# A change to a kernel

A Trainium2 kernel in Tile for eight cores. Each change is traced through the code before it is run; then its result is given, and at the end why.

## The inputs

From the reference program:

~~~python
kernel_name = 'mk_prb_d1_jaxref_r4_f2f730'
~~~

The reference program's inputs, by name, type and shape, before any split over the cores:

~~~text
L0_attn_x: bfloat16 [16, 512, 256]
L0_attn_Wq: bfloat16 [256, 256]
L0_attn_Wk: bfloat16 [256, 256]
L0_attn_Wv: bfloat16 [256, 256]
L0_attn_Wo: bfloat16 [256, 256]
L0_ffn_router_w: bfloat16 [32, 256]
L0_ffn_router_bias: bfloat16 [32]
L0_ffn_gate_w: bfloat16 [32, 128, 256]
L0_ffn_up_w: bfloat16 [32, 128, 256]
L0_ffn_down_w: bfloat16 [32, 256, 128]
L0_ffn_sgate_w: bfloat16 [512, 256]
L0_ffn_sup_w: bfloat16 [512, 256]
L0_ffn_sdown_w: bfloat16 [256, 512]
~~~

## The kernel

This version passes the check below.

~~~python
import math
from contextlib import ExitStack
from concourse import mybir, bass
from concourse.libnrt import ArmIdentity, get_dma_mask_from_physical
BF = mybir.dt.bfloat16
F32 = mybir.dt.float32
I32 = mybir.dt.int32
U32 = mybir.dt.uint32
U16 = mybir.dt.uint16
F16 = mybir.dt.float16
A = mybir.ActivationFunctionType
OP = mybir.AluOpType
AX = mybir.AxisListType
GRP = [list(range(8))]
def input_shard_spec():
    return {"L0_attn_x": (("core_a", "core_b", "hbm"), None, None)}
def kernel(tc, ins, outs):
    nc = tc.nc
    out = outs[0]
    x_d = ins["L0_attn_x"][:, :, :].rearrange("b t d -> (b t) d")
    w_d = {k: ins["L0_" + k] for k in ("attn_Wq", "attn_Wk", "attn_Wv", "attn_Wo", "ffn_router_w", "ffn_router_bias",
                                       "ffn_gate_w", "ffn_up_w", "ffn_down_w", "ffn_sgate_w", "ffn_sup_w", "ffn_sdown_w")}
    with tc.sbuf_pool(name="c", bufs=1) as cp, tc.sbuf_pool(name="w", bufs=2) as wp:
        xt = cp.tile([128, 8, 256], BF, name="xt")
        for b in range(2):
            nc.sync.dma_start(out=xt[:, 4 * b:4 * b + 4, :], in_=x_d[512 * b:512 * b + 512, :].rearrange("(j p) d -> p j d", p=128))
        def load_n(eng, name, src, c, tag=None):
            t = (wp.tile([128, c, src.shape[1]], BF, name=name, tag=tag, bufs=14) if tag else
                 cp.tile([128, c, src.shape[1]], BF, name=name))
            eng.dma_start(out=t[:], in_=src.rearrange("(c p) d -> p c d", p=128))
            return t
        rw = cp.tile([32, 256], BF, name="rw")
        nc.sync.dma_start(out=rw[:], in_=w_d["ffn_router_w"][:, :])
        rb = cp.tile([128, 32], BF, name="rb")
        nc.sync.dma_start(out=rb[:], in_=w_d["ffn_router_bias"][:].partition_broadcast(128))
        wkN = load_n(nc.scalar, "wkN", w_d["attn_Wk"][:, :], 2)
        wqN = load_n(nc.scalar, "wqN", w_d["attn_Wq"][:, :], 2)
        wvN = load_n(nc.scalar, "wvN", w_d["attn_Wv"][:, :], 2)
        dum = cp.tile([128, 1], F32, name="dum")
        nc.vector.memset(dum[:], 0.0)
        nc.scalar.activation(dum[:], dum[:], A.Sin)
        xT = wp.tile([128, 2, 1024], BF, name="xT", tag="xo", bufs=1)
        for c in range(2):
            nc.sync.dma_start_transpose(out=xT[:, c, :], in_=x_d[:, c * 128:(c + 1) * 128])
        gT = cp.tile([128, 2, 4096], BF, name="gT")
        uT = cp.tile([128, 2, 4096], BF, name="uT")
        dT = cp.tile([128, 1, 8192], BF, name="dT")
        g_d = w_d["ffn_gate_w"][:, :, :].rearrange("e h d -> (e h) d")
        u_d = w_d["ffn_up_w"][:, :, :].rearrange("e h d -> (e h) d")
        d_d = w_d["ffn_down_w"][:, :, :].rearrange("e d h -> (e d) h")
        for o in range(4):
            for (t, src) in ((gT, g_d), (uT, u_d)):
                for c in range(2):
                    nc.sync.dma_start_transpose(out=t[:, c, 1024 * o:1024 * o + 1024], in_=src[1024 * o:1024 * o + 1024, c * 128:(c + 1) * 128])
            for c in range(2):
                r = 2048 * o + 1024 * c
                nc.sync.dma_start_transpose(out=dT[:, 0, r:r + 1024], in_=d_d[r:r + 1024, :])
        sgN = load_n(nc.sync, "sgN", w_d["ffn_sgate_w"][:, :], 4, "xg")
        suN = load_n(nc.sync, "suN", w_d["ffn_sup_w"][:, :], 4, "xg")
        sdN = load_n(nc.sync, "sdN", w_d["ffn_sdown_w"][:, :], 2, "xg")
        woN = load_n(nc.sync, "woN", w_d["attn_Wo"][:, :], 2)
        z = cp.tile([128, 128], BF, name="z")
        nc.vector.memset(z[:], 0.0)
        ident = cp.tile([128, 128], BF, name="ident")
        nc.gpsimd.affine_select(out=ident[:], in_=z[:], pattern=[[-1, 128]], compare_op=OP.not_equal, fill=1.0,
                                base=0, channel_multiplier=1)
        pi = cp.tile([128, 2], I32, name="pi")
        nc.gpsimd.iota(pi[:, 0:1], pattern=[[0, 1]], base=0, channel_multiplier=1)
        ti = wp.tile([128, 512], I32, name="ti", tag="y")
        nc.gpsimd.iota(ti[:], pattern=[[1, 512]], base=0, channel_multiplier=0)
        ones = cp.tile([128, 128], BF, name="ones")
        nc.vector.memset(ones[:], 1.0)
        cmask = cp.tile([128, 128], BF, name="cmask")
        nc.gpsimd.affine_select(out=cmask[:], in_=ones[:], pattern=[[1, 128]], compare_op=OP.is_ge, fill=0.0,
                                base=0, channel_multiplier=-1)
        onh = cp.tile([128, 128], F16, name="onh")
        nc.vector.memset(onh[:], 1.0)
        tri = cp.tile([128, 128], F16, name="tri")
        nc.gpsimd.affine_select(out=tri[:], in_=onh[:], pattern=[[1, 128]], compare_op=OP.is_gt, fill=0.0,
                                base=0, channel_multiplier=-1)
        pm = cp.tile([128, 2], I32, name="pm")
        nc.vector.tensor_scalar(out=pm[:, 0:1], in0=pi[:, 0:1], scalar1=7, scalar2=None, op0=OP.bitwise_and)
        nc.vector.tensor_scalar(out=pm[:, 1:2], in0=pi[:, 0:1], scalar1=16, scalar2=None, op0=OP.bitwise_and)
        pf = cp.tile([128, 4], F32, name="pf")
        nc.vector.tensor_scalar(out=pf[:, 0:1], in0=pm[:, 0:1], scalar1=-0.125, scalar2=None, op0=OP.mult)
        nc.vector.tensor_scalar(out=pf[:, 1:2], in0=pm[:, 1:2], scalar1=-0.25 / 16, scalar2=0.25,
                                op0=OP.mult, op1=OP.add)
        nc.vector.memset(pf[:, 2:3], 10000.0)
        ve = cp.tile([128, 8], F32, name="ve")
        mh = cp.tile([128, 4], F32, name="mh")
        nc.vector.memset(mh[:], -0.5)
        nc.gpsimd.tensor_tensor(out=pf[:, 3:4], in0=pf[:, 2:3], in1=pf[:, 0:1], op=OP.pow)
        nc.vector.tensor_scalar(out=pf[:, 3:4], in0=pf[:, 3:4], scalar1=1.0 / (2 * math.pi), scalar2=None, op0=OP.mult)
        ang = wp.tile([128, 512], F32, name="ang", tag="y")
        nc.vector.tensor_scalar(out=ang[:], in0=ti[:], scalar1=pf[:, 3:4], scalar2=pf[:, 1:2], op0=OP.mult, op1=OP.add)
        cs = cp.tile([128, 512], F32, name="cs")
        nc.vector.tensor_scalar(out=cs[:], in0=ang[:], scalar1=12582912.0, scalar2=None, op0=OP.add)
        const_last = nc.vector.scalar_tensor_tensor(out=ang[:], in0=cs[:], scalar=12582912.0, in1=ang[:], op0=OP.subtract, op1=OP.subtract)
        id2i = cp.tile([128, 16], I32, name="id2i")
        nc.gpsimd.iota(id2i[:], pattern=[[256, 4], [0, 4]], base=0, channel_multiplier=2)
        id2 = cp.tile([128, 16], F16, name="id2")
        nc.vector.tensor_copy(out=id2[:], in_=id2i[:])
        iorep = cp.tile([128, 128, 16], F16, name="iorep")
        m16a = cp.tile([128, 8], F16, name="m16a")
        m16 = cp.tile([128, 8], F16, name="m16")
        s16 = cp.tile([128, 8, 16], F16, name="s16")
        s16r = cp.tile([128, 16], F32, name="s16r")
        fold = cp.tile([128, 4, 2, 16], BF, name="fold")
        i4 = ident[:].rearrange("p (a b c) -> p a b c", a=4, b=2)
        foldm = fold[:].rearrange("p a b c -> p (a b c)")
        wqE = cp.tile([128, 2, 512], BF, name="wqE")
        wkE = cp.tile([128, 2, 512], BF, name="wkE")
        wvT = cp.tile([128, 2, 256], BF, name="wvT")
        woT = cp.tile([128, 2, 256], BF, name="woT")
        sgT = cp.tile([128, 2, 512], BF, name="sgT")
        suT = cp.tile([128, 2, 512], BF, name="suT")
        sdT = cp.tile([128, 4, 256], BF, name="sdT")
        rwT = cp.tile([128, 2, 32], BF, name="rwT")
        xn = cp.tile([128, 8, 256], BF, name="xn")
        xnT = cp.tile([128, 2, 512, 2], BF, name="xnT")
        vaug = cp.tile([128, 8, 16, 17], BF, name="vaug")
        res = xn
        acc = cp.tile([128, 8, 256], F32, name="acc")
        st = cp.tile([128, 8, 6], F32, name="st")
        mv = cp.tile([128, 8, 2], F32, name="mv")
        rstd = cp.tile([128, 8], F32, name="rstd")
        nmr = cp.tile([128, 8], F32, name="nmr")
        idx = cp.tile([128, 2, 32, 8], U16, name="idx")
        swr = cp.tile([128, 32], F32, name="swr")
        rbf = cp.tile([128, 32], F32, name="rbf")
        sli = cp.tile([128, 8, 4], I32, name="sli")
        dg = cp.tile([128, 8, 128, 4], BF, name="dg")
        RL = cp.tile([128, 2, 4, 4, 4], F32, name="RL")
        with tc.psum_pool(name="pS", bufs=2) as pS, tc.psum_pool(name="pY", bufs=1) as pY, tc.psum_pool(name="pO", bufs=1) as pO, \
                tc.tile_pool(name="dr", bufs=1, space=bass.MemoryType.DRAM) as dr, ExitStack() as stk:
            gu_cm = ExitStack()
            pM = gu_cm.enter_context(tc.psum_pool(name="pM", bufs=2))
            yd = [dr.tile([4096, 256], BF, name="yd%d" % b) for b in range(2)]
            dve_last = [None]
            rts = {}
            s4s = {}
            pool_last = [None]
            def layernorm(b):
                js = slice(4 * b, 4 * b + 4)
                for j in range(4 * b, 4 * b + 4):
                    nc.vector.bn_stats(out=st[:, j, :], in_=xt[:, j, :])
                    nc.vector.bn_aggr(out=mv[:, j, :], in_=st[:, j, :])
                nc.vector.tensor_scalar(out=ve[:, js], in0=mv[:, js, 1], scalar1=1e-5, scalar2=None, op0=OP.add)
                pool_last[0] = nc.gpsimd.tensor_tensor(out=rstd[:, js], in0=ve[:, js], in1=mh[:, 0:4], op=OP.pow)
                nc.vector.scalar_tensor_tensor(out=nmr[:, js], in0=mv[:, js, 0], scalar=-1.0, in1=rstd[:, js], op0=OP.mult, op1=OP.mult)
            def PP(b):
                return pY
            def TG(b):
                return "y"
            def normalize(b):
                for j in range(4 * b, 4 * b + 4):
                    (nc.gpsimd if b else nc.vector).tensor_scalar(out=xn[:, j, :], in0=xt[:, j, :], scalar1=rstd[:, j:j + 1], scalar2=nmr[:, j:j + 1],
                                            op0=OP.mult, op1=OP.add)
                for kt in range(2):
                    pt = (pY if b else pS).tile([128, 4, 128], BF, name="pt", tag="y" if b else "s")
                    for j in range(4):
                        nc.tensor.transpose(pt[:, j, :], xn[:, 4 * b + j, kt * 128:(kt + 1) * 128], ident[:])
                    if True:
                        nc.scalar.activation(xnT[:, b, :, kt], pt[:].rearrange("p j t -> p (j t)"), A.Copy)
            def load_router():
                pt = pY.tile([128, 2, 32], BF, name="ptr", tag="y")
                for kt in range(2):
                    nc.tensor.transpose(pt[:, kt, :], rw[:, kt * 128:(kt + 1) * 128], ident[0:32, 0:32])
                nc.vector.tensor_copy(out=rwT[:], in_=pt[:])
                ps = pY.tile([128, 32], F32, name="psr", tag="y")
                for kt in range(2):
                    nc.tensor.matmul(ps[:], lhsT=ones[:], rhs=rwT[:, kt, :], start=kt == 0, stop=kt == 1)
                nc.vector.tensor_copy(out=swr[:], in_=ps[:])
                nc.vector.tensor_copy(out=rbf[:], in_=rb[:])
            def wtrans(src, nr, nk, pool, tag):
                pt = pool.tile([128, nk, nr * 128], BF, name="ptw", tag=tag)
                for k in range(nk):
                    for r in range(nr):
                        nc.tensor.transpose(pt[:, k, r * 128:r * 128 + 128], src[:, r, k * 128:k * 128 + 128], ident[:])
                return pt
            def ext(src, dst):
                pt = wtrans(src, 2, 2, pS, "s")
                v = pt[:].rearrange("p k (h i) -> p (k h) i", h=16)
                d = dst[:].rearrange("p k (h i) -> p (k h) i", h=16)
                nc.scalar.activation(d[:, :, 0:16], v[:, :, :], A.Copy)
                nc.scalar.activation(d[:, :, 16:24], v[:, :, 8:16], A.Copy, scale=-1.0)
                nc.scalar.activation(d[:, :, 24:32], v[:, :, 0:8], A.Copy)
            def wcopy(src, dst, nr, nk, pool, tag):
                pt = wtrans(src, nr, nk, pool, tag)
                nc.scalar.activation(dst[:], pt[:], A.Copy)
            def route(b, mid=None):
                js = slice(4 * b, 4 * b + 4)
                def bj(t):
                    return t.unsqueeze(1).to_broadcast([128, 4, 32])
                def be(t):
                    return t.unsqueeze(2).to_broadcast([128, 4, 32])
                pr = PP(b).tile([128, 4, 32], F32, name="pr", tag=TG(b))
                for j in range(4):
                    for kt in range(2):
                        nc.tensor.matmul(pr[:, j, :], lhsT=xT[:, kt, (4 * b + j) * 128:(4 * b + j + 1) * 128], rhs=rwT[:, kt, :],
                                         start=kt == 0, stop=kt == 1)
                t1 = wp.tile([128, 4, 32], F32, name="t1")
                lg = wp.tile([128, 4, 32], F32, name="lg")
                nc.vector.tensor_tensor(out=t1[:], in0=bj(swr[:]), in1=be(nmr[:, js]), op=OP.mult)
                nc.vector.tensor_tensor(out=t1[:], in0=t1[:], in1=bj(rbf[:]), op=OP.add)
                nc.vector.tensor_tensor(out=lg[:], in0=pr[:], in1=be(rstd[:, js]), op=OP.mult)
                nc.vector.tensor_tensor(out=lg[:], in0=lg[:], in1=t1[:], op=OP.add)
                mx = wp.tile([128, 4], F32, name="mx")
                nc.vector.tensor_reduce(out=mx[:], in_=lg[:], axis=AX.X, op=OP.max)
                lgl = nc.vector.tensor_tensor(out=lg[:], in0=lg[:], in1=be(mx[:]), op=OP.subtract)
                ex = wp.tile([128, 4, 32], F32, name="ex")
                nc.scalar.activation(ex[:], lg[:], A.Exp)
                if mid is not None:
                    with tc.issue_after(lgl.ins):
                        mid()
                v8 = wp.tile([128, 4, 8], F32, name="v8")
                i8x = wp.tile([128, 4, 8], U32, name="i8x")
                for j in range(4):
                    nc.vector.max(out=v8[:, j, :], in_=ex[:, j, :])
                for j in range(4):
                    nc.vector.max_index(out=i8x[:, j, :], in_max=v8[:, j, :], in_values=ex[:, j, :])
                ek = wp.tile([128, 4, 4], F16, name="ek")
                nc.vector.tensor_copy(out=ek[:], in_=i8x[:, :, 0:4])
                ohe = wp.tile([128, 32, 16], F16, name="ohe")
                nc.vector.tensor_tensor(out=ohe[:], in0=iorep[:, 0:32, :],
                                        in1=ek[:].rearrange("p j k -> p (j k)").unsqueeze(1).to_broadcast([128, 32, 16]), op=OP.is_equal)
                mk2 = wp.tile([128, 32, 4, 2], F16, name="mk2")
                o4 = ohe[:].rearrange("p e (j k) -> p e j k", j=4)
                nc.vector.tensor_tensor(out=mk2[:], in0=o4[:, :, :, 0:2], in1=o4[:, :, :, 2:4], op=OP.add)
                msk = wp.tile([128, 32, 4], F16, name="msk")
                nc.vector.tensor_tensor(out=msk[:], in0=mk2[:, :, :, 0], in1=mk2[:, :, :, 1], op=OP.add)
                prk = PP(b).tile([128, 4, 32], F32, name="prk", tag=TG(b))
                for jj in range(4):
                    for j2 in range(jj + 1):
                        nc.tensor.matmul(prk[:, jj, :], lhsT=tri[:] if j2 == jj else onh[:], rhs=msk[:, :, j2],
                                         start=j2 == 0, stop=j2 == jj)
                ohid = wp.tile([128, 32, 16], F16, name="ohid")
                nc.vector.tensor_tensor(out=ohid[:], in0=ohe[:], in1=id2[:].unsqueeze(1).to_broadcast([128, 32, 16]), op=OP.mult)
                rk1 = wp.tile([128, 32, 4, 4], F16, name="rk1")
                nc.vector.tensor_tensor(out=rk1[:], in0=ohe[:].rearrange("p e (j k) -> p e j k", j=4),
                                        in1=prk[:].rearrange("p j e -> p e j").unsqueeze(3).to_broadcast([128, 32, 4, 4]), op=OP.mult)
                rk = wp.tile([128, 16], F32, name="rk")
                nc.vector.tensor_reduce(out=rk[:], in_=rk1[:].rearrange("p e j k -> p (j k) e"), axis=AX.X, op=OP.add)
                rkh = wp.tile([128, 16], F16, name="rkh")
                nc.vector.tensor_copy(out=rkh[:], in_=rk[:])
                ohc = wp.tile([128, 128, 16], F16, name="ohc", tag="hs")
                nc.vector.tensor_tensor(out=ohc[:], in0=iorep[:], in1=rkh[:].unsqueeze(1).to_broadcast([128, 128, 16]), op=OP.is_equal)
                plt = PP(b).tile([128, 32], F32, name="plt", tag=TG(b))
                for jk in range(16):
                    nc.tensor.matmul(plt[:], lhsT=ohc[:, :, jk], rhs=ohid[:, :, jk], start=jk == 0, stop=jk == 15)
                lm = wp.tile([128, 8, 32], F16, name="lm")
                nc.vector.tensor_tensor(out=lm[:], in0=plt[:].unsqueeze(1).to_broadcast([128, 8, 32]),
                                        in1=m16[:].unsqueeze(2).to_broadcast([128, 8, 32]), op=OP.mult)
                pix = PP(b).tile([128, 8, 32], F32, name="pix", tag=TG(b))
                nc.tensor.matmul(pix[:].rearrange("p a e -> p (a e)"), lhsT=s16[:].rearrange("p a c -> p (a c)"),
                                 rhs=lm[:].rearrange("p a e -> p (a e)"), start=True, stop=True)
                dve_last[0] = nc.vector.tensor_copy(out=idx[:, b].rearrange("p e a -> p a e"), in_=pix[:])
                sl = wp.tile([128, 16], F32, name="sl")
                nc.vector.scalar_tensor_tensor(out=sl[:], in0=ek[:].rearrange("p j k -> p (j k)"), scalar=128.0, in1=rk[:], op0=OP.mult, op1=OP.add)
                nc.vector.tensor_scalar(out=sli[:, js, :], in0=sl[:].rearrange("p (j k) -> p j k", j=4), scalar1=4095.0, scalar2=None, op0=OP.min)
                rts[b] = (ex, v8, msk, rk)
                return ex, v8, ek, rk
            def route_tail(b, ex, v8, ek, rk):
                js = slice(4 * b, 4 * b + 4)
                zz = wp.tile([128, 4], F32, name="zz")
                nc.vector.tensor_reduce(out=zz[:], in_=ex[:], axis=AX.X, op=OP.add)
                s4 = wp.tile([128, 4], F32, name="s4")
                nc.vector.tensor_reduce(out=s4[:], in_=v8[:, :, 0:4], axis=AX.X, op=OP.add)
                nc.vector.scalar_tensor_tensor(out=s4[:], in0=zz[:], scalar=1e-12, in1=s4[:], op0=OP.mult, op1=OP.max)
                nc.vector.reciprocal(out=s4[:], in_=s4[:])
                s4s[b] = s4
                wk = wp.tile([128, 4, 4], BF, name="wk")
                nc.vector.tensor_tensor(out=wk[:], in0=v8[:, :, 0:4], in1=s4[:].unsqueeze(2).to_broadcast([128, 4, 4]), op=OP.mult)
                for j in range(4):
                    nc.vector.tensor_tensor(out=dg[:, 4 * b + j], in0=idrep[:], in1=wk[:, j, :].unsqueeze(1).to_broadcast([128, 128, 4]), op=OP.mult)
            def vproj(b):
                pv = pS.tile([128, 4, 256], F32, name="pv", tag="s")
                for j in range(4):
                    for kt in range(2):
                        nc.tensor.matmul(pv[:, j, :], lhsT=xnT[:, b, j * 128:j * 128 + 128, kt],
                                         rhs=wvT[:, kt, :], start=kt == 0, stop=kt == 1)
                nc.scalar.activation(vaug[:, 4 * b:4 * b + 4, :, 0:16], pv[:].rearrange("p j (h i) -> p j h i", h=16), A.Copy)
            act_last = [None]
            cnt = [0]
            def swiglu(o, p, n):
                th = wp.tile([128, 256], BF, name="th", bufs=3)
                act_last[0] = nc.scalar.activation(th[:, 0:n], p[:, 0, 0:n], A.Silu)
                nc.vector.tensor_tensor(out=o, in0=th[:, 0:n], in1=p[:, 1, 0:n], op=OP.mult)
            def moe(b, fill):
                pend = []
                def down():
                    q, e2, hh, py, y = pend.pop(0)
                    for ee in range(2):
                        e = 4 * q + 2 * e2 + ee
                        nc.tensor.matmul(py[:, 2 * e2 + ee, :], lhsT=hh[:, ee * 128:ee * 128 + 128], rhs=dT[:, 0, e * 256:e * 256 + 256],
                                         start=True, stop=True)
                    if e2 == 0:
                        nc.scalar.activation(y[:, 0:2, :], py[:, 0:2, :], A.Copy)
                    else:
                        nc.vector.tensor_copy(out=y[:, 2:4, :], in_=py[:, 2:4, :])
                        nc.sync.dma_start(out=yd[b][512 * q:512 * q + 512, :].rearrange("(e c) d -> c e d", e=4), in_=y[:])
                for q in range(8):
                    xg = wp.tile([128, 512, 2], BF, name="xg", bufs=14)
                    nc.gpsimd.indirect_copy(xg[:], xnT[:, b], idx[:, b, 4 * q:4 * q + 4, :].rearrange("p e a -> p (e a)"),
                                            i_know_this_is_slow=True)
                    y = wp.tile([128, 4, 256], BF, name="y")
                    py = pS.tile([128, 4, 256], F32, name="py", tag="s")
                    for e2 in range(2):
                        p = pM.tile([128, 2, 256], F32, name="gu", tag="gu")
                        for (s, w) in ((0, gT), (1, uT)):
                            for ee in range(2):
                                e4 = 2 * e2 + ee
                                e = 4 * q + e4
                                for kt in range(2):
                                    nc.tensor.matmul(p[:, s, ee * 128:ee * 128 + 128], lhsT=w[:, kt, e * 128:e * 128 + 128],
                                                     rhs=xg[:, e4 * 128:e4 * 128 + 128, kt], start=kt == 0, stop=kt == 1)
                        hh = wp.tile([128, 256], BF, name="hh", bufs=3)
                        swiglu(hh[:], p, 256)
                        pend.append((q, e2, hh, py, y))
                        if len(pend) > 1:
                            down()
                        fill(2 * q + e2)
                down()
            qs, ks = {}, {}
            def qk(b, g, src=None):
                gs = slice(g * 128, (g + 1) * 128) if isinstance(g, int) else bass.ds(g * 128, 128)
                if src is not None:
                    pk = pY.tile([128, 512], F32, name="pk", tag="y")[:]
                    pq = pO.tile([128, 512], F32, name="pq", tag="o")[:]
                elif b == 0:
                    pk = pM.tile([128, 512], F32, name="pk", tag="gu")[:]
                    pq = pM.tile([128, 512], F32, name="pq", tag="gu")[:]
                else:
                    p = pS.tile([128, 2, 512], F32, name="pqk", tag="s")
                    pk, pq = p[:, 0, :], p[:, 1, :]
                for (p, w) in ((pk, wkE), (pq, wqE)):
                    for kt in range(2):
                        nc.tensor.matmul(p, lhsT=w[:, kt, gs], rhs=xnT[:, b, :, kt] if src is None else src[:, :, kt], start=kt == 0, stop=kt == 1)
                kc = wp.tile([128, 512], BF, name="kc")
                qs[b, str(g)] = wp.tile([128, 512], BF, name="qs", tag="qs" if src is None else "xg", bufs=4 if src is None else 14)
                ks[b, str(g)] = wp.tile([128, 512], BF, name="ks", tag="ks" if src is None else "xg", bufs=4 if src is None else 14)
                nc.vector.tensor_tensor(out=kc[:], in0=pk, in1=cs[:], op=OP.mult)
                nc.vector.tensor_tensor(out=qs[b, str(g)][:], in0=pq, in1=cs[:], op=OP.mult)
                p2 = pO.tile([128, 512], F32, name="pk2", tag="o")
                nc.tensor.matmul(p2[:], lhsT=foldm, rhs=kc[:], start=True, stop=True)
                nc.scalar.activation(ks[b, str(g)][:], p2[:], A.Copy)
                return qs[b, str(g)], ks[b, str(g)]
            Es = {}
            eo = [0, 512, 1024, 896]
            def score_steps(b, g):
                k_, q_ = ks[b, str(g)], qs[b, str(g)]
                steps = []
                def score(dst, h, j):
                    nc.tensor.matmul(dst, lhsT=k_[32 * h:32 * h + 32, 128 * j:128 * j + 128],
                                     rhs=q_[32 * h:32 * h + 32, 128 * j:512], start=True, stop=True)
                def step(js, n, hp):
                    box = []
                    def mm():
                        cnt[0] += 1
                        if b and cnt[0] % 3 == 2:
                            ps = p3.tile([128, 2, 512], F32, name="ps", tag="s3")
                        else:
                            ps = pS.tile([128, 2, 512], F32, name="ps", tag="s")
                        box.append(ps)
                        o = 0
                        for j in js:
                            for h2 in range(2):
                                score(ps[:, h2, o:o + 512 - 128 * j], 2 * hp + h2, j)
                            o += 512 - 128 * j
                    def ex():
                        if (b, g) not in Es:
                            Es[b, g] = wp.tile([128, 4, 1280], BF, name="E")
                        E = Es[b, g]
                        act_last[0] = nc.scalar.activation(E[:, 2 * hp:2 * hp + 2, eo[js[0]]:eo[js[0]] + n], box[0][:, :, 0:n], A.Exp, scale=0.25)
                    return mm, ex
                for js, n in (((0,), 512), ((1, 3), 512), ((2,), 256)):
                    for hp in range(2):
                        steps.append(step(js, n, hp))
                return steps
            def masks(b, g):
                E = Es[b, g]
                for j in range(4):
                    nc.vector.tensor_tensor(out=E[:, :, eo[j]:eo[j] + 128], in0=E[:, :, eo[j]:eo[j] + 128],
                                            in1=cmask[:].unsqueeze(1).to_broadcast([128, 4, 128]), op=OP.mult)
            def scores(b, g, steps=None, done=0):
                steps = score_steps(b, g) if steps is None else steps
                for n, (mm, ex) in enumerate(steps):
                    if n >= done:
                        mm()
                    ex()
                masks(b, g)
            def pv_group(b, g):
                E = Es[b, g]
                po = pO.tile([128, 4, 4, 17], F32, name="po", tag="o")
                for i in range(4):
                    for h in range(4):
                        for j in range(i + 1):
                            c0 = eo[j] + 128 * (i - j)
                            nc.tensor.matmul(po[:, i, h, :], lhsT=E[:, h, c0:c0 + 128],
                                             rhs=vaug[:, 4 * b + j, 4 * g + h, :], start=j == 0, stop=j == i)
                rl = RL[:, b, g]
                nc.vector.reciprocal(out=rl, in_=po[:, :, :, 16])
                nc.vector.tensor_tensor(out=osb[:, b, :, 4 * g:4 * g + 4, :], in0=po[:, :, :, 0:16],
                                        in1=rl.unsqueeze(3).to_broadcast([128, 4, 4, 16]), op=OP.mult)
            def shared_tile(b, hs, n):
                c, h = n // 2, n % 2
                p = (pO if n % 2 else pY).tile([128, 2, 256], F32, name="gus", tag="o" if n % 2 else "y")
                for (s, w) in ((0, sgT), (1, suT)):
                    for kt in range(2):
                        nc.tensor.matmul(p[:, s, :], lhsT=w[:, kt, c * 128:c * 128 + 128],
                                         rhs=xnT[:, b, h * 256:h * 256 + 256, kt], start=kt == 0, stop=kt == 1)
                swiglu(hs[:, c, h * 256:h * 256 + 256], p, 256)
            def base(b, hs, yks=None, tiles=range(4)):
                for i in tiles:
                    pc = pY.tile([128, 256], F32, name="pc", tag="y")
                    ts = slice(i * 128, i * 128 + 128)
                    mm = [(hs[:, c, ts], sdT[:, c, :]) for c in range(4)]
                    if yks is not None:
                        mm += [(dg[:, 4 * b + i, :, k], yks[i][:, k, :]) for k in range(4)]
                    for n, (l, r) in enumerate(mm):
                        nc.tensor.matmul(pc[:], lhsT=l, rhs=r, start=n == 0, stop=n == len(mm) - 1)
                    nc.vector.tensor_tensor(out=acc[:, 4 * b + i, :], in0=pc[:], in1=xt[:, 4 * b + i, :], op=OP.add)
            oTs = {}
            def out_t(b, kt):
                if kt == 0:
                    oTs[b] = wp.tile([128, 2, 512], BF, name="oT", bufs=1)
                pt = pO.tile([128, 4, 128], BF, name="pt", tag="o")
                for i in range(4):
                    nc.tensor.transpose(pt[:, i, :], osb[:, b, i, 8 * kt:8 * kt + 8, :], ident[:])
                nc.vector.tensor_copy(out=oTs[b][:, kt, :], in_=pt[:].rearrange("p j t -> p (j t)"))
            def proj(b):
                oT = oTs[b]
                for i in range(0, 4, 2):
                    pf2 = (pY if i else pO).tile([128, 2, 256], F32, name="pf2", tag="y" if i else "o")
                    for ii in range(2):
                        ts = slice((i + ii) * 128, (i + ii) * 128 + 128)
                        for kt in range(2):
                            nc.tensor.matmul(pf2[:, ii, :], lhsT=oT[:, kt, ts], rhs=woT[:, kt, :], start=kt == 0, stop=kt == 1)
                    nc.vector.tensor_tensor(out=res[:, 4 * b + i:4 * b + i + 2, :], in0=pf2[:], in1=acc[:, 4 * b + i:4 * b + i + 2, :], op=OP.add)
            def final(b):
                out_t(b, 0)
                out_t(b, 1)
                proj(b)
            def all_set(v, n):
                cn = wp.tile([128, 1], F32, name="cn")
                nc.vector.tensor_reduce(out=cn[:], in_=v, axis=AX.X, op=OP.add)
                cb = wp.tile([128, 1], BF, name="cb")
                nc.vector.tensor_copy(out=cb[:], in_=cn[:])
                pg = pY.tile([1, 1], F32, name="pg", tag="y")
                nc.tensor.matmul(pg[:], lhsT=cb[:], rhs=ones[:, 0:1], start=True, stop=True)
                ci = wp.tile([1, 1], I32, name="ci")
                nc.vector.tensor_scalar(out=ci[:], in0=pg[:], scalar1=128.0 * n - 0.5, scalar2=None, op0=OP.is_ge)
                return nc.values_load(ci[:], min_val=0, max_val=1)
            def guard(b):
                ck = wp.tile([128, 80], F32, name="ck")
                rl = RL[:, b].rearrange("p g i h -> p (g i h)")
                nc.vector.tensor_scalar(out=ck[:, 64:80], in0=rts[b][3][:], scalar1=127.5, scalar2=None, op0=OP.is_lt)
                nc.vector.tensor_scalar(out=ck[:, 0:64], in0=rl, scalar1=1e-25, scalar2=None, op0=OP.is_ge)
                nc.vector.scalar_tensor_tensor(out=ck[:, 0:64], in0=rl, scalar=1e25, in1=ck[:, 0:64], op0=OP.is_le, op1=OP.mult)
                return all_set(ck[:], 80), ck
            def fallback(b, hs, ck):
                wd = wp.tile([128, 4, 32], F32, name="wd", bufs=1)
                ex, v8, msk, rk = rts[b]
                nc.vector.tensor_tensor(out=wd[:], in0=ex[:], in1=msk[:].rearrange("p e j -> p j e"), op=OP.mult)
                nc.vector.tensor_tensor(out=wd[:], in0=wd[:], in1=s4s[b][:].unsqueeze(2).to_broadcast([128, 4, 32]), op=OP.mult)
                base(b, hs)
                with tc.If(all_set(ck[:, 0:64], 64) < 1, preferred_fallthrough_block=False):
                    kio = wp.tile([128, 512], I32, name="kio", tag="xg", bufs=14)
                    nc.gpsimd.iota(kio[:], pattern=[[1, 512]], base=0, channel_multiplier=0)
                    kif = wp.tile([128, 512], F32, name="kif", tag="xg", bufs=14)
                    nc.vector.tensor_copy(out=kif[:], in_=kio[:])
                    thi = wp.tile([128, 4], I32, name="thi", bufs=1)
                    nc.gpsimd.iota(thi[:], pattern=[[128, 4]], base=0, channel_multiplier=1)
                    thr = wp.tile([128, 4], F32, name="thr", bufs=1)
                    nc.vector.tensor_copy(out=thr[:], in_=thi[:])
                    with tc.For_i(0, 4) as g:
                        q_, k_ = qk(b, g, xnT[:, b])
                        vg = wp.tile([128, 4, 4, 17], BF, name="vg", tag="th", bufs=3)
                        nc.vector.tensor_copy(out=vg[:], in_=vaug[:, 4 * b:4 * b + 4, bass.ds(g * 4, 4), :])
                        with tc.For_i(0, 4) as i:
                            neg = wp.tile([128, 512], F32, name="neg", tag="xg", bufs=14)
                            nc.vector.tensor_scalar(out=neg[:], in0=kif[:], scalar1=thr[:, bass.ds(i, 1)], scalar2=-1e30, op0=OP.is_gt, op1=OP.mult)
                            qi = wp.tile([128, 128], BF, name="qi", tag="th", bufs=3)
                            nc.vector.tensor_copy(out=qi[:], in_=q_[:, bass.ds(i * 128, 128)])
                            og = wp.tile([128, 4, 16], BF, name="og", tag="th", bufs=3)
                            for h in range(4):
                                hs = slice(32 * h, 32 * h + 32)
                                ps = pO.tile([128, 512], F32, name="ps", tag="o")
                                nc.tensor.matmul(ps[:], lhsT=qi[hs, :], rhs=k_[hs, :], start=True, stop=True)
                                sm = wp.tile([128, 512], F32, name="sm", tag="y")
                                nc.vector.tensor_tensor(out=sm[:], in0=ps[:], in1=neg[:], op=OP.add)
                                mx = wp.tile([128, 1], F32, name="amx")
                                nc.vector.tensor_reduce(out=mx[:], in_=sm[:], axis=AX.X, op=OP.max)
                                nm = wp.tile([128, 1], F32, name="anm")
                                nc.gpsimd.tensor_scalar(out=nm[:], in0=mx[:], scalar1=-0.25, scalar2=None, op0=OP.mult)
                                P = wp.tile([128, 512], BF, name="P", tag="hh", bufs=3)
                                nc.scalar.activation(P[:], sm[:], A.Exp, bias=nm[:], scale=0.25)
                                pt = pY.tile([128, 4, 128], BF, name="pt", tag="y")
                                for j in range(4):
                                    nc.tensor.transpose(pt[:, j, :], P[:, 128 * j:128 * j + 128], ident[:])
                                PT = wp.tile([128, 4, 128], BF, name="PT", tag="hh", bufs=3)
                                nc.scalar.activation(PT[:], pt[:], A.Copy)
                                po = pO.tile([128, 17], F32, name="po", tag="o")
                                for j in range(4):
                                    nc.tensor.matmul(po[:], lhsT=PT[:, j, :], rhs=vg[:, j, h, :], start=j == 0, stop=j == 3)
                                rl = wp.tile([128, 1], F32, name="arl")
                                nc.vector.reciprocal(out=rl[:], in_=po[:, 16:17])
                                nc.scalar.activation(og[:, h, :], po[:, 0:16], A.Copy, scale=rl[:])
                            nc.vector.tensor_copy(out=osb[:, b, bass.ds(i, 1), bass.ds(g * 4, 4), :].rearrange("p i h d -> p (i h) d"), in_=og[:])
                with tc.For_i(0, 32) as e:
                    we = wp.tile([128, 4], F32, name="we")
                    nc.vector.tensor_copy(out=we[:], in_=wd[:, :, bass.ds(e, 1)].rearrange("p i e -> p (i e)"))
                    gu = wp.tile([128, 2, 2, 128], BF, name="gue", tag="xg", bufs=14)
                    nc.vector.tensor_copy(out=gu[:, 0], in_=gT[:, :, bass.ds(e * 128, 128)])
                    nc.vector.tensor_copy(out=gu[:, 1], in_=uT[:, :, bass.ds(e * 128, 128)])
                    de = wp.tile([128, 256], BF, name="de", tag="xg", bufs=14)
                    nc.vector.tensor_copy(out=de[:], in_=dT[:, 0, bass.ds(e * 256, 256)])
                    for h in range(2):
                        p = pO.tile([128, 2, 256], F32, name="gu", tag="o")
                        for s in range(2):
                            for kt in range(2):
                                nc.tensor.matmul(p[:, s, :], lhsT=gu[:, s, kt, :],
                                                 rhs=xnT[:, b, h * 256:h * 256 + 256, kt], start=kt == 0, stop=kt == 1)
                        hh = wp.tile([128, 256], BF, name="hh", tag="hh", bufs=3)
                        th = wp.tile([128, 256], BF, name="th", bufs=3)
                        nc.scalar.activation(th[:], p[:, 0, :], A.Tanh, scale=0.5)
                        sg = wp.tile([128, 256], F32, name="sg", tag="y")
                        nc.vector.scalar_tensor_tensor(out=sg[:], in0=th[:], scalar=1.0, in1=p[:, 0, :], op0=OP.add, op1=OP.mult)
                        nc.vector.scalar_tensor_tensor(out=hh[:], in0=sg[:], scalar=0.5, in1=p[:, 1, :], op0=OP.mult, op1=OP.mult)
                        for ii in range(2):
                            i = 2 * h + ii
                            py = pY.tile([128, 256], F32, name="py", tag="y")
                            nc.tensor.matmul(py[:], lhsT=hh[:, 128 * ii:128 * ii + 128], rhs=de[:], start=True, stop=True)
                            ac = acc[:, 4 * b + i, :]
                            nc.vector.scalar_tensor_tensor(out=ac, in0=py[:], scalar=we[:, i:i + 1], in1=ac, op0=OP.mult, op1=OP.add)
                final(b)
            last = [None]
            def gather(b):
                yks = []
                for i in range(4):
                    yk = wp.tile([128, 4, 256], BF, name="yk", tag="xg", bufs=14)
                    yks.append(yk)
                    for k in range(4):
                        last[0] = nc.gpsimd.indirect_dma_start(out=yk[:, k, :], out_offset=None, in_=yd[b][:, :],
                                                               in_offset=bass.IndirectOffsetOnAxis(ap=sli[:, 4 * b + i, k:k + 1], axis=0))
                return yks
            nc.scalar.activation(cs[:], ang[:], A.Sin, scale=-6.2831845)
            nc.vector.tensor_reduce(out=s16r[:], in_=ident[:].rearrange("p (a b) -> p b a", a=8), axis=AX.X, op=OP.add)
            nc.vector.tensor_copy(out=s16[:], in_=s16r[:].unsqueeze(1).to_broadcast([128, 8, 16]))
            for s in range(2):
                const_last = nc.vector.tensor_tensor(out=fold[:, :, s, :], in0=i4[:, :, 0, :], in1=i4[:, :, 1, :], op=OP.add)
            ext(wkN, wkE)
            ext(wqN, wqE)
            with tc.issue_after(const_last.ins):
                layernorm(0)
                load_router()
            rstd0 = pool_last[0]
            normalize(0)
            wcopy(wvN, wvT, 2, 2, pO, "o")
            with tc.issue_after(rstd0.ins):
                nc.gpsimd.memset(vaug[:, :, :, 16], 1.0)
                nc.gpsimd.tensor_copy(out=iorep[:], in_=ti[:, 0:128].unsqueeze(2).to_broadcast([128, 128, 16]))
                idrep = cp.tile([128, 128, 4], BF, name="idrep")
                nc.gpsimd.affine_select(out=m16a[:], in_=onh[:, 0:8], pattern=[[-16, 8]], compare_op=OP.is_ge, fill=0.0,
                                        base=0, channel_multiplier=1)
                nc.gpsimd.affine_select(out=m16[:], in_=m16a[:], pattern=[[16, 8]], compare_op=OP.is_ge, fill=0.0,
                                        base=15, channel_multiplier=-1)
            qk(0, 0)
            vproj(0)
            rt0 = route(0, lambda: layernorm(1))
            idx0 = dve_last[0]
            qk(0, 1)
            scores(0, 0)
            with tc.issue_after(idx0.ins):
                rt1 = route(1)
            osb = wp.tile([128, 2, 4, 16, 16], BF, name="osb", tag="xo", bufs=1)
            normalize(1)
            for g in range(1, 4):
                if g < 3:
                    qk(0, g + 1)
                scores(0, g)
                pv_group(0, g - 1)
            pv_group(0, 3)
            with tc.issue_after(act_last[0].ins):
                hs0 = wp.tile([128, 4, 512], BF, name="hs")
                hs1 = wp.tile([128, 4, 512], BF, name="hs")
                def fill0(u):
                    if u == 0:
                        wcopy(sgN, sgT, 4, 2, pO, "o")
                    elif u == 2:
                        wcopy(suN, suT, 4, 2, pO, "o")
                    elif 5 <= u < 13:
                        shared_tile(0, hs0, u - 5)
                    elif u == 13:
                        wcopy(sdN, sdT, 2, 4, pO, "o")
                    elif u == 15:
                        wcopy(woN, woT, 2, 2, pO, "o")
                def fill1(u):
                    if u < 8:
                        shared_tile(1, hs1, u)
                moe(0, fill0)
                moe(1, fill1)
            silu_last = act_last[0]
            gu_cm.close()
            p3 = stk.enter_context(tc.psum_pool(name="p3", bufs=1))
            yA = gather(0)
            yB = gather(1)
            tc.hold_ready_signals(GRP, behind=last[0].ins)
            nc.scalar.activation(idrep[:], ident[:].unsqueeze(2).to_broadcast([128, 128, 4]), A.Copy)
            vproj(1)
            qk(1, 0)
            qk(1, 1)
            with tc.issue_after(dve_last[0].ins):
                route_tail(0, *rt0)
                route_tail(1, *rt1)
            qk(1, 2)
            qk(1, 3)
            base(0, hs0, yA)
            final(0)
            PA = {}
            for k in range(128):
                a = ArmIdentity(k, n=128)
                PA[a.logical] = a.pa
            pid = nc.sync.partition_id()
            def send(pieces):
                for arm in tc.SwitchCoreId([mybir.EngineType.Pool]):
                    r = arm.logical % 8
                    t = PA[arm.logical - r]
                    m = get_dma_mask_from_physical(arm.pa.phys, t.phys)
                    for (d, j0, n, sem) in pieces:
                        cc.remote_dma(d[:, r], res[:, j0:j0 + n, :], remote_sem=sem, pid=t.pnc,
                                      routing_id=t.rid, dma_engine_mask=m)
                    if r == 0:
                        tot = 0
                        for s in range(8):
                            tot += bin(get_dma_mask_from_physical(PA[arm.logical + s].phys, t.phys)).count("1")
                        for (d, j0, n, sem) in pieces:
                            cc.wait_inc(sem, tot, acquire=[d])
                with tc.If(pid == 0):
                    for (d, j0, n, sem) in pieces:
                        bb, j1 = j0 // 4, j0 % 4
                        nc.sync.dma_start(out=out[:, :, :].rearrange("(r b) t d -> b r (t d)", b=2)[bb, :, 32768 * j1:32768 * (j1 + n)].rearrange("r (a f) -> r a f", a=8),
                                          in_=obuf[bb, :, j1:j1 + n].rearrange("r j p d -> r (j p d)").rearrange("r (a f) -> r a f", a=8))
            obuf = nc.dram_tensor("obuf", [2, 8, 4, 128, 256], BF)
            dA, dB = [obuf[b].rearrange("r j p d -> p r j d") for b in range(2)]
            with tc.collective(replica_groups=GRP, shared_outs=[obuf[:, :, :, :, :]], sems=5) as cc:
                with tc.issue_after(silu_last.ins):
                    scores(1, 0)
                    scores(1, 1)
                pv_group(1, 0)
                s2 = score_steps(1, 2)
                ok, ck = guard(0)
                for mm, _ in s2[0:3]:
                    mm()
                with tc.If(ok < 1, preferred_fallthrough_block=False):
                    fallback(0, hs0, ck)
                send([(dA, 0, 4, cc.sems[0])])
                scores(1, 2, s2, 3)
                pv_group(1, 1)
                scores(1, 3)
                base(1, hs1, yB, (0, 1))
                pv_group(1, 2)
                out_t(1, 0)
                base(1, hs1, yB, (2, 3))
                pv_group(1, 3)
                ok, ck = guard(1)
                out_t(1, 1)
                proj(1)
                with tc.If(ok < 1, preferred_fallthrough_block=False):
                    fallback(1, hs1, ck)
                send([(dB[:, :, i:i + 1], 4 + i, 1, cc.sems[1 + i]) for i in range(4)])
~~~

## The check

Each version is built for the chip and then run in the instruction-level simulator with its race detector on. The run must end, and the outputs must be finite and agree with the reference within bounds. A version can fail by a data race, a semaphore race, a deadlock, NaN or inf, wrong values, a read of memory that it has not written, or a refusal by the build. The simulator fills memory that was never written with NaN and refuses most reads of bytes that still belong to an earlier tile. Tile gives a tile its slot at its first write; tiles of one tag take their slots in the order in which the code first writes them, while other ready work may be reordered; a deadlock over slots is found when the kernel is built.

## Change 1, to the kernel above

~~~diff
--- before.py
+++ after.py
@@ -507,32 +507,34 @@
                                 nc.vector.reciprocal(out=rl[:], in_=po[:, 16:17])
                                 nc.scalar.activation(og[:, h, :], po[:, 0:16], A.Copy, scale=rl[:])
                             nc.vector.tensor_copy(out=osb[:, b, bass.ds(i, 1), bass.ds(g * 4, 4), :].rearrange("p i h d -> p (i h) d"), in_=og[:])
-                with tc.For_i(0, 32) as e:
-                    we = wp.tile([128, 4], F32, name="we")
-                    nc.vector.tensor_copy(out=we[:], in_=wd[:, :, bass.ds(e, 1)].rearrange("p i e -> p (i e)"))
-                    gu = wp.tile([128, 2, 2, 128], BF, name="gue", tag="xg", bufs=14)
-                    nc.vector.tensor_copy(out=gu[:, 0], in_=gT[:, :, bass.ds(e * 128, 128)])
-                    nc.vector.tensor_copy(out=gu[:, 1], in_=uT[:, :, bass.ds(e * 128, 128)])
-                    de = wp.tile([128, 256], BF, name="de", tag="xg", bufs=14)
-                    nc.vector.tensor_copy(out=de[:], in_=dT[:, 0, bass.ds(e * 256, 256)])
-                    for h in range(2):
-                        p = pO.tile([128, 2, 256], F32, name="gu", tag="o")
-                        for s in range(2):
-                            for kt in range(2):
-                                nc.tensor.matmul(p[:, s, :], lhsT=gu[:, s, kt, :],
-                                                 rhs=xnT[:, b, h * 256:h * 256 + 256, kt], start=kt == 0, stop=kt == 1)
-                        hh = wp.tile([128, 256], BF, name="hh", tag="hh", bufs=3)
-                        th = wp.tile([128, 256], BF, name="th", bufs=3)
-                        nc.scalar.activation(th[:], p[:, 0, :], A.Tanh, scale=0.5)
-                        sg = wp.tile([128, 256], F32, name="sg", tag="y")
-                        nc.vector.scalar_tensor_tensor(out=sg[:], in0=th[:], scalar=1.0, in1=p[:, 0, :], op0=OP.add, op1=OP.mult)
-                        nc.vector.scalar_tensor_tensor(out=hh[:], in0=sg[:], scalar=0.5, in1=p[:, 1, :], op0=OP.mult, op1=OP.mult)
-                        for ii in range(2):
-                            i = 2 * h + ii
-                            py = pY.tile([128, 256], F32, name="py", tag="y")
-                            nc.tensor.matmul(py[:], lhsT=hh[:, 128 * ii:128 * ii + 128], rhs=de[:], start=True, stop=True)
-                            ac = acc[:, 4 * b + i, :]
-                            nc.vector.scalar_tensor_tensor(out=ac, in0=py[:], scalar=we[:, i:i + 1], in1=ac, op0=OP.mult, op1=OP.add)
+                with tc.For_i(0, 32, 2) as e0:
+                    for u in range(2):
+                        e = e0 + u
+                        we = wp.tile([128, 4], F32, name="we")
+                        nc.vector.tensor_copy(out=we[:], in_=wd[:, :, bass.ds(e, 1)].rearrange("p i e -> p (i e)"))
+                        gu = wp.tile([128, 2, 2, 128], BF, name="gue", tag="xg", bufs=14)
+                        nc.vector.tensor_copy(out=gu[:, 0], in_=gT[:, :, bass.ds(e * 128, 128)])
+                        nc.vector.tensor_copy(out=gu[:, 1], in_=uT[:, :, bass.ds(e * 128, 128)])
+                        de = wp.tile([128, 256], BF, name="de", tag="xg", bufs=14)
+                        nc.vector.tensor_copy(out=de[:], in_=dT[:, 0, bass.ds(e * 256, 256)])
+                        for h in range(2):
+                            p = pO.tile([128, 2, 256], F32, name="gu", tag="o")
+                            for s in range(2):
+                                for kt in range(2):
+                                    nc.tensor.matmul(p[:, s, :], lhsT=gu[:, s, kt, :],
+                                                     rhs=xnT[:, b, h * 256:h * 256 + 256, kt], start=kt == 0, stop=kt == 1)
+                            hh = wp.tile([128, 256], BF, name="hh", tag="hh", bufs=3)
+                            th = wp.tile([128, 256], BF, name="th", bufs=3)
+                            nc.scalar.activation(th[:], p[:, 0, :], A.Tanh, scale=0.5)
+                            sg = wp.tile([128, 256], F32, name="sg", tag="y")
+                            nc.vector.scalar_tensor_tensor(out=sg[:], in0=th[:], scalar=1.0, in1=p[:, 0, :], op0=OP.add, op1=OP.mult)
+                            nc.vector.scalar_tensor_tensor(out=hh[:], in0=sg[:], scalar=0.5, in1=p[:, 1, :], op0=OP.mult, op1=OP.mult)
+                            for ii in range(2):
+                                i = 2 * h + ii
+                                py = pY.tile([128, 256], F32, name="py", tag="y")
+                                nc.tensor.matmul(py[:], lhsT=hh[:, 128 * ii:128 * ii + 128], rhs=de[:], start=True, stop=True)
+                                ac = acc[:, 4 * b + i, :]
+                                nc.vector.scalar_tensor_tensor(out=ac, in0=py[:], scalar=we[:, i:i + 1], in1=ac, op0=OP.mult, op1=OP.add)
                 final(b)
             last = [None]
             def gather(b):
~~~

### Trace

1. The diff has one hunk, inside `fallback(b, hs, ck)`.
 - `with tc.For_i(0, 32) as e:` becomes `with tc.For_i(0, 32, 2) as e0:`, so the dynamic loop has 16 trips in place of 32.
 - `for u in range(2):` and `e = e0 + u` are new. They feed `bass.ds(e, 1)` on `wd`, `bass.ds(e * 128, 128)` on `gT` and `uT`, and `bass.ds(e * 256, 256)` on `dT`.
 - The remaining lines are only indented. Each trip now makes twice as many tiles of wp tags `we` (2 slots), `xg` (14), `hh` (3), `th` (3) and `y` (2), and of PSUM tags `o` (pO, 1) and `y` (pY, 1).
 - `final(b)` keeps its indentation and stays outside the loop.

2. Index coverage. Trip 0 has e0 = 0 and gives e = 0, 1. Trip 8 has e0 = 16 and gives e = 16, 17. The last trip has e0 = 30 and gives e = 30, 31. The step of 2 divides 32, so every expert appears exactly once, in the old order.
 The largest accesses are `wd[:, :, 31:32]` in a dimension of 32, `gT[:, :, 3968:4096]` in 4096, and `dT[:, 0, 7936:8192]` in 8192. All three end exactly at the edge and none passes it.

3. Could the builder bound e0 by 31 rather than 30, so that e0 + 1 = 32 looks out of range? For that bound, `bass.ds(e, 1)` would reach 33 of 32 and the build would refuse it. The printed code does not show the bound kept for a stepped loop variable. The values actually reached stop at 30, and a loop with a start, an end and a step is a documented form of `For_i`, with 16 exact trips here. Nothing printed shows a refusal, so this remains a residual risk and not a finding.

4. Is `e0 + u` a legal value? The old code multiplies loop values, as in `bass.ds(g * 4, 4)` and `bass.ds(e * 128, 128)`. The new one adds a Python integer and then multiplies: (e0 + 1) * 128. This is an ordinary register expression built from the loop value and lowered for the engine; no hand-written register is rewritten underneath it. The consumers are all `nc.vector.tensor_copy`, so only the Vector engine needs the extra values. The matmuls take `gu`, `de` and static slices. At e0 = 30, u = 1 the byte offset into `dT` is 31 * 512 = 15872, an even number and thus aligned for bf16. For `wd` it is 31 * 4 = 124, a multiple of 4. The Trainium skill's SBUF page asks for a start at a multiple of the element size, and both meet it.

5. Names. `u` is local to `fallback`; `fill0(u)` and `fill1(u)` have their own parameter. `e` is assigned before `we` reads it. `i = 2 * h + ii` rebinds the earlier loop name after the attention loop has ended, as before. `hs` is rebound to a slice in that attention loop, but `base(b, hs)` stands above it and the changed loop reads no `hs`. No moved read finds another meaning.

6. Slots of `we`. Trip body: u = 0 writes slot A, u = 1 writes slot B. The last reader of u = 0's tile is the fourth `scalar_tensor_tensor` with `scalar=we[:, i:i + 1]` (h = 1, ii = 1). Slot B is free for u = 1, so that copy may even run ahead without touching A. On the next trip the back edge is a drain with an all-engine barrier by default, so A is no longer read. Closed by the two default slots of `wp`.

7. Slots of `xg`. Each trip now writes gue(0), de(0), gue(1), de(1): at most 4 live. Which other holders can exist? In `fallback(0, ...)` `yB` was gathered by `gather(1)` and is still wanted by `base(1, hs1, yB, ...)`, holding 4. `yA` was consumed by `base(0, hs0, yA)` before. Even with `yA` counted, 8 + 4 = 12, under 14. In `fallback(1, ...)` `base(1, ...)` has already been written above the `If`, so fewer remain. The attention branch's `kio`, `kif`, `neg`, `qs` and `ks` belong to the inner `If`, which is scheduled as one unit before this loop. No cycle over `xg` arises.

8. Slots of `hh` and `th`. A trip writes four of each into three slots, where formerly it wrote two. Does the fourth wait on something that itself waits on the fourth? The fourth `th` (u = 1, h = 1) takes the slot of the first (u = 0, h = 0), whose last reader is `sg`'s `scalar_tensor_tensor` of that same step, earlier in the code. The fourth `hh` takes the slot whose last readers are the two `py` matmuls of u = 0, h = 0. Those need only `de(0)` and pY's slot. All prerequisites precede the fourth write, so the waits run one way. `sg` in wp tag `y` likewise goes round two slots with four tiles: the third waits for the `hh` write of the first.

9. PSUM. `pO` tag `o` has one slot and four `p` tiles per trip. `p` for u = 1, h = 0 may be written only after `p` for u = 0, h = 1 has been read by `Tanh`, by the `sg` instruction and by the `hh` instruction. None of these depends on the later `p`. `pY` tag `y` has one slot and eight `py` tiles, each freed by its accumulation into `acc`. That accumulation needs `we` and `acc` only. Can the one-slot rotations of `o` and `y` wait on each other across u? `p`(1, 0) waits on reads by Scalar and Vector; `py`(0, 1, ii) waits on `hh`(0, 1), which comes from `p`(0, 1). The chain goes forward only.
 Each `p` is 2 * 256 * 4 = 2048 bytes, one bank; its two `s` halves are complete two-matmul groups done one after the other. The PSUM page of the Trainium skill says a later group's `first_mm` clears bits and not data, so half 0 is kept when half 1 starts.

10. The running sum in `acc`. u = 0 and u = 1 both read and write `acc[:, 4 * b + i, :]`. Within one trip these are ordinary Vector accesses to the same tile, tracked as read-after-write. The skill's Vector page warns that a same-engine read-after-write is not safe by DRAIN alone, and Tile adds the needed waits for tracked tiles; no critical block hides these accesses. Formerly the back edge separated two experts; now tile dependencies do, exactly as `ii` = 0, 1 already lie beside other tracked accesses. The order of additions for each i stays e = 0 to 31, so rounding is unchanged.

11. Neighbours and space. No tag gets a larger tile and no pool gets a slot, so SBUF and PSUM sums do not move. No printed wait or increment is removed; `final(b)` still reads `acc` after the whole loop.
 On inputs where `ok` is 1, the `If` body is built but not run. Where it runs, steps 2 and 10 give the same arithmetic.

12. Weighing: no race, wrong index or slot cycle was found. The riskiest new access is `dT[:, 0, bass.ds(e * 256, 256)]` at e = e0 + 1, closed by `tc.For_i(0, 32, 2)`, whose last value is 30. What remains is a build refusal if the stepped loop's bound is taken loosely, or if the added register expression is not accepted. Both are possible rather than shown, so the forecast is a pass.

Verdict before the run: it passes the check (chance of passing: 88 in 100).

### Result

The version passed the check.

## Why change 1 passed

A near version deadlocked:

~~~text
concourse.bass_interp.DeadlockException: Deadlock detected!
Tile kio_2092 (needed by I-2041, BassTileConditionalBlock from kernel.py::657) is waiting for a slot of tag 'xg' of pool 'w' (bufs=14); only 4 of that tag's slots are held (by yk_1685, yk_1698, yk_1711, yk_1724), but this control-flow block can't start until as many are free as its body uses.
Tile E_3094 (needed by I-3095, InstActivation from kernel.py::374) is waiting for a slot of tag 'E' (without tag= or offset=, a tile's tag is its name) of pool 'w' (bufs=2); all of that tag's slots are held by E_1931, E_3026.
[cut]
~~~

From that version to this one:

~~~diff
--- before.py
+++ after.py
@@ -508,6 +508,6 @@
                                 nc.scalar.activation(og[:, h, :], po[:, 0:16], A.Copy, scale=rl[:])
                             nc.vector.tensor_copy(out=osb[:, b, bass.ds(i, 1), bass.ds(g * 4, 4), :].rearrange("p i h d -> p (i h) d"), in_=og[:])
-                with tc.For_i(0, 32, 4) as e0:
-                    for u in range(4):
+                with tc.For_i(0, 32, 2) as e0:
+                    for u in range(2):
                         e = e0 + u
                         we = wp.tile([128, 4], F32, name="we")
~~~

The fragile place is tag `xg` of pool `w`, with 14 slots, when `fallback(0, hs0, ck)` is built. The rule comes from the near version's message: a "control-flow block can't start until as many are free as its body uses". So the whole outer `If` needs its slots at the start.

At that point four slots are held by `yk` tiles, leaving 10. They are likely `yB`, read only by `base(1, hs1, yB, ...)`, which is written after the block. Its `pc` shares the one-slot PSUM tag `y` with the block's tiles, and tiles of one tag are first written in code order. `yB` therefore cannot drain first.

The body's `xg` tiles are `kio`, `kif`, `qs`, `ks` and `neg`, five in all, plus `gue` and `de` per unrolled expert.

- One expert: 5 + 2 = 7.
- Two, this version: 5 + 4 = 9, within 10.
- Four, the near version: 5 + 8 = 13, over 10.

The eight expert tiles alone would fit in 10, so the attention branch's tiles must be counted too. The message names `kio`, an attention tile, as needed by the block. It prints no total: the sums are counted from the code, and they agree with all three results. `for u in range(2):` is the line that keeps the block startable, with one slot to spare. The stalled `E_3094` is likely downstream of the blocked `If`. The deadlock was found at build, so no program reached a chip.

The trace in hindsight. The forecast was right. Step 7 looked at the deciding tag but counted wrongly. "At most 4 live" leaves out the five attention tiles that the outer block also needs; the need is 9. "Even with yA counted, 8 + 4 = 12, under 14" should be 8 + 9 = 17, over 14. The pass needs `yA` released, which `base(0, hs0, yA)` allows; the real sum is 4 + 9 = 13. Its ground that the inner `If` is "scheduled as one unit before this loop" does not help, because the enclosing `If` asks for its slots at its start. By step 7's way of counting, with `yA` released, the near version needs 8 expert tiles + 4 of `yB` = 12 and would have fitted. The result settles the doubts of steps 3 and 12: the stepped loop's bound and `e0 + u` were accepted by the build.

To carry over. When a loop inside a Tile conditional is unrolled, take each tag in which tiles whose readers come after the block hold slots, add up the tag's tiles over the whole conditional, nested branches included, and compare the sum with the slots left free by those tiles.
